# Score-based top-k row selection, cross-attention over context, scatter into the output

A Trainium2 kernel in raw Bass, and a series of changes to it. Each change is traced through the code, then its result is given.

The kernel scores 224 rows of `x` in each of 8 batches, picks the 10 best, runs 16-head cross-attention of those rows over 750 context positions, and writes the results over the chosen rows of a copy of `x`. Each engine has its own program, and semaphores order every transfer between them: sync issues most loads, gpsimd builds constants and issues the gather and scatter, tensor does the matmuls, vector does scoring, ranking and softmax statistics, and scalar does exponentials and copies. Batches 0 and 1 take a fast route through ranks and one-hot matmuls, while batches 2 to 7 go through top-k instructions and an indirect gather. Context columns and rows stream through two buffers each, `ctx_c` and `ctx_r`, which later batches reload after `logits_done` and `mix_ready`. The softmax denominators collect in `prob_sum`, whose last 32 rows gpsimd clears first, because `sum_probs` fills only 125 of its 128 rows.

## The inputs

The reference program's inputs, by name, type and shape:

~~~text
x: float32 [8, 224, 512]
ctx_1024: float32 [8, 750, 512]
L0_xattn_in_proj_w: float32 [1536, 512]
L0_xattn_in_proj_b: float32 [1536]
L0_xattn_out_w: float32 [512, 512]
L0_xattn_out_b: float32 [512]
L0_xattn_score_w: float32 [1, 512]
L0_xattn_score_b: float32 [1]
~~~

## The kernel

This version passes the check below. Parts that the changes do not touch are left out, as marked.

~~~python
from contextlib import ExitStack
import concourse.bass as bass
from concourse import mybir
F32 = mybir.dt.float32
I32 = mybir.dt.int32
U32 = mybir.dt.uint32
ALU = mybir.AluOpType
ACT = mybir.ActivationFunctionType
AX = mybir.AxisListType
B, N, D, S = 8, 224, 512, 750
HEADS, TOPK = 16, 10
DH = D // HEADS
P = 128
DT = D // P
HPT = P // DH
S_T = 6
S_P = S // S_T
BANK_T = S_T // 2
X_P = N // 2
HQ = HEADS * TOPK
GROUPS = [(0, 2), (2, B)]
GB = max(b1 - b0 for b0, b1 in GROUPS)
BQ = B * TOPK
SCALE = float(DH) ** -0.5
LOWEST = -3.4028234663852886e38
QK_STEPS = DT
HC = HPT * TOPK
QUAD = 32
CB = HQ // QUAD
QUADS = P // QUAD
QK_UNITS = 2 * QK_STEPS
WARM_WEIGHTS, WARM_SCORES, WARM_RANKS = (256,), (512,), (256, 128)
X_ROW = D + 8
LEAST = 1.401298464324817e-45
FIRST = GROUPS[0][1]
PART = 32
TILE = 64
COL_PARTS = [[(0, 2), (2, 3), (3, 4)], [(0, 1), (1, 2), (2, 4)]]
EARLY_COPIES = 5
def build(nc, x, x_lines, ctx_rows, ctx_cols, wq, wk, wv, wo, in_bias, out_b, score_row, out):
# ... lines 41 to 44 left out
    with stack:
        def sb(name, shape, dt=F32):
            return stack.enter_context(nc.sbuf_tensor(name, shape, dt))
        def ps(name, shape):
            return stack.enter_context(nc.psum_tensor(name, shape, F32))
        def sem(name):
            return stack.enter_context(nc.semaphore(name))
# ... lines 52 to 59 left out
        score_w_sb = sb("score_w_sb", [X_P, D + 1])
        score_line = sb("score_line", [1, D])
        ctx_c = [sb(f"ctx_c{n}", [P, DT, S_T, S_P]) for n in range(2)]
        ctx_r = [sb(f"ctx_r{n}", [P, S_T, D]) for n in range(2)]
# ... lines 64 to 76 left out
        parts = sb("parts", [P, D])
        head_mask = sb("head_mask", [P, HPT])
        products = [sb(f"product{j}", [X_P, D + 1]) for j in range(2)]
        scores = sb("scores", [X_P, 2, B])
        score_rest = sb("score_rest", [GB, N])
        top = sb("top", [GB, 16])
        top_idx = sb("top_idx", [GB, 16], U32)
        idx_diag = sb("idx_diag", [QUAD, QUADS - 1, QUAD])
        idx_cols = sb("idx_cols", [QUAD, QUADS - 1])
        named = [sb(f"named{j}", [P, QUAD]) for j in range(2)]
# ... lines 87 to 90 left out
        picked_T = [sb(f"picked_T{g}", [P, DT, b1 * TOPK]) for g, (b0, b1) in enumerate(GROUPS)]
        q_diag = [sb(f"q_diag{g}", [P, DT, b1 - b0, HPT, TOPK])
                  for g, (b0, b1) in enumerate(GROUPS)]
        q_sb = [sb(f"q_sb{g}", [P, DT, b1 - b0, TOPK]) for g, (b0, b1) in enumerate(GROUPS)]
# ... lines 95 to 136 left out
        x_in = [sem(f"x_in{b}") for b in range(B)]
        score_w_in, bias_in, out_b_in = sem("score_w_in"), sem("bias_in"), sem("out_b_in")
        wq_in, wk_in, wv_in, wo_in = sem("wq_in"), sem("wk_in"), sem("wv_in"), sem("wo_in")
        ctx_c_in = [sem(f"ctx_c_in{n}") for n in range(2)]
        part_cols_in = [[sem(f"part_cols_in{b}{k}") for k in range(len(COL_PARTS[b]))] for b in range(FIRST)]
        ctx_r_in = [sem(f"ctx_r_in{n}") for n in range(2)]
        consts_cleared, numbers_done, vec_consts = sem("consts_cleared"), sem("numbers_done"), sem("vec_consts")
        ident_done, edge_done, own_done, ties_done, hot_cleared = sem("ident_done"), sem("edge_done"), sem("own_done"), sem("ties_done"), sem("hot_cleared")
        regroup_done, mask_done = sem("regroup_done"), sem("mask_done")
        score_w_ps_done, score_w_done = sem("score_w_ps_done"), sem("score_w_done")
        scored, scores_T, topk_step = sem("scored"), sem("scores_T"), sem("topk_step")
        diag_done, spread_done, ranked = sem("diag_done"), sem("spread_done"), sem("ranked")
        idx_diag_done, idx_summed, idx_ready = sem("idx_diag_done"), sem("idx_summed"), sem("idx_ready")
        names_cleared, name_step = sem("names_cleared"), sem("name_step")
        hot_done, parts_ps_done = sem("hot_done"), sem("parts_ps_done")
        parts_done = [sem(f"parts_done{half}") for half in range(2)]
        gathered = sem("gathered")
        picked_T_ps, picked_T_done = [[sem(f"{name}{g}") for g in range(2)] for name in ("picked_T_ps", "picked_T_done")]
        q_ps, q_biased, q_done = sem("q_ps"), sem("q_biased"), sem("q_done")
        qk_ps, qk_done = sem("qk_ps"), sem("qk_done")
        pair_done, low_copied, high_copied = sem("pair_done"), sem("low_copied"), sem("high_copied")
        logits_done, max_step, shift_spread, shift_done = sem("logits_done"), sem("max_step"), sem("shift_spread"), sem("shift_done")
        heads_cleared, key_heads_done, key_rows_done = sem("heads_cleared"), sem("key_heads_done"), sem("key_rows_done")
        key_dot_ps, key_dot_done = sem("key_dot_ps"), sem("key_dot_done")
        heads_scaled = sem("heads_scaled")
        shifted, exp_done, sum_done = sem("shifted"), sem("exp_done"), sem("sum_done")
        sums_cleared, inv_step, inv_done = sem("sums_cleared"), sem("inv_step"), sem("inv_done")
        mix_ready = [sem(f"mix_ready{n}") for n in range(2)]
        mix_out = [sem(f"mix_out{n}") for n in range(2)]
        o_ps, o_done, y_ps, y_done = sem("o_ps"), sem("o_done"), sem("y_ps"), sem("y_done")
        y_T_ps_done = sem("y_T_ps_done")
        y_T_done = [sem(f"y_T_done{k}") for k in range(3)]
        x_copied, scattered = sem("x_copied"), sem("scattered")
        block = stack.enter_context(nc.Block())
        @block.sync
        def _(sp):
            def load_cols(b, n):
                sp.dma_start(ctx_c[n][:, :, :, :], ctx_cols[b, :, :, :, :]).then_inc(ctx_c_in[n], 16)
            def load_cols_part(b, k):
                fs = slice(*COL_PARTS[b][k])
                sp.dma_start(ctx_c[b][:, fs, :, :], ctx_cols[b, :, fs, :, :]).then_inc(part_cols_in[b][k], 16)
            def load_rows(b, n):
                sp.dma_start(ctx_r[n][:, :, :], ctx_rows[b, :, :, :]).then_inc(ctx_r_in[n], 16)
            def load_x(b0, b1):
                for b in range(b0, b1):
                    sp.dma_start(x_sb[:, b, :, :], x_lines[b, :, :, :]).then_inc(x_in[b], 16)
            def copy_x(b):
                sp.dma_start(out_pairs[:, b, :, :], x_sb[0:X_P, b, :, 0:D]).then_inc(x_copied, 16)
            load_x(0, 3)
            sp.dma_start(wq_sb[:, :, :], wq).then_inc(wq_in, 16)
            load_x(3, 4)
            sp.dma_start(wk_sb[:, :, :], wk).then_inc(wk_in, 16)
            load_x(4, 5)
            load_cols_part(0, 0)
            load_x(5, 6)
            load_cols_part(0, 1)
            load_cols_part(0, 2)
            load_x(6, 7)
            load_cols_part(1, 0)
            load_x(7, 8)
            load_cols_part(1, 1)
            load_cols_part(1, 2)
            load_rows(0, 0)
            load_rows(1, 1)
            for b in range(B):
                sp.wait_ge(x_in[b], 16)
            sp.wait_ge(logits_done, 1)
            load_cols(2, 0)
            sp.wait_ge(logits_done, 2)
            load_cols(3, 1)
            sp.wait_ge(mix_ready[1], 1)
            load_rows(2, 0)
            sp.wait_ge(mix_ready[1], 2)
            load_rows(3, 1)
            sp.dma_start(wv_sb[:, :, :], wv).then_inc(wv_in, 16)
            sp.dma_start(wo_sb[:, :, :], wo).then_inc(wo_in, 16)
            for b in range(EARLY_COPIES):
                copy_x(b)
            sp.wait_ge(logits_done, 3)
            load_cols(4, 0)
            for b in range(5, B):
                sp.wait_ge(logits_done, b - 1)
                load_cols(b, b % 2)
                sp.wait_ge(mix_ready[1], b - 2)
                load_rows(b - 1, (b - 1) % 2)
                copy_x(EARLY_COPIES + b - 5)
            sp.wait_ge(mix_ready[1], B - 2)
            load_rows(B - 1, (B - 1) % 2)
            sp.wait_ge(scattered, 16)
        @block.gpsimd
        def _(pool):
            pool.iota(row_base_i[:, :], pattern=[[0, 1]], base=GROUPS[1][0] * N, channel_multiplier=N).then_inc(numbers_done, 1)
            pool.iota(row_name_i[:, :], pattern=[[1, 2]], base=0, channel_multiplier=2).then_inc(numbers_done, 1)
            pool.iota(place_i[:, :], pattern=[[1, TOPK]], base=0, channel_multiplier=0).then_inc(numbers_done, 1)
            pool.memset(ident[:, :], 0.0).then_inc(consts_cleared, 1)
            pool.memset(score_w_sb[:, D:D + 1], 1.0).then_inc(edge_done, 1)
            pool.wait_ge(consts_cleared, 1)
            pool.affine_select(out=ident[:, :], in_=ident[:, :], compare_op=ALU.not_equal, fill=1.0,
                               base=0, pattern=[[-1, P]], channel_multiplier=1).then_inc(ident_done, 1)
            pool.memset(first_wins[:, :, :, :], -LEAST).then_inc(consts_cleared, 1)
            pool.wait_ge(consts_cleared, 2)
            for j in range(2):
                pool.affine_select(out=first_wins[:, j, :, :], in_=first_wins[:, j, :, :], compare_op=ALU.is_gt, fill=0.0,
                                   base=j, pattern=[[-1, 2], [-2, X_P]], channel_multiplier=2).then_inc(ties_done, 1)
            pool.memset(one_hot[:, :, :], 0.0).then_inc(hot_cleared, 1)
            pool.memset(own_batch[:, :, :], 0.0).then_inc(consts_cleared, 1)
            pool.memset(idx_diag[:, :, :], 0.0).then_inc(consts_cleared, 1)
            pool.wait_ge(consts_cleared, 4)
            pool.affine_select(out=own_batch[:, :, :], in_=own_batch[:, :, :], compare_op=ALU.not_equal, fill=1.0,
                               base=0, pattern=[[-1, GB], [0, TOPK]], channel_multiplier=1).then_inc(own_done, 1)
            pool.memset(idx_diag[0:1, 0, TOPK:2 * TOPK], float(N)).then_inc(own_done, 1)
            pool.memset(regroup[:, :, :], 0.0).then_inc(regroup_done, 1)
            pool.memset(head_mask[:, :], 0.0).then_inc(mask_done, 1)
            pool.memset(key_heads[:, :, :], 0.0).then_inc(heads_cleared, 1)
            for i in range(2 * FIRST):
                pool.wait_ge(regroup_done, i + 1)
                pool.affine_select(out=regroup[:, i // 2, :], in_=regroup[:, i // 2, :], compare_op=ALU.not_equal, fill=1.0,
                                   base=-PART * i, pattern=[[-1, TOPK]], channel_multiplier=1).then_inc(regroup_done, 1)
            pool.wait_ge(regroup_done, 2 * FIRST + 1)
            pool.wait_ge(mask_done, 1)
            for h in range(HPT):
                pool.memset(head_mask[h * DH:(h + 1) * DH, h:h + 1], 1.0).then_inc(mask_done, 1)
            pool.wait_ge(mask_done, 1 + HPT)
            pool.memset(named[1][:, :], 0.0).then_inc(names_cleared, 1)
            pool.wait_ge(names_cleared, 1)
            pool.memset(prob_sum[P - QUAD:P, :, :], 0.0).then_inc(sums_cleared, 1)
            pool.wait_ge(idx_ready, QUADS - 1)
            pool.indirect_dma_start(out=picked[:, :], out_offset=None, in_=x_rows,
                                    in_offset=bass.IndirectOffsetOnAxis(ap=row_idx[:, 0:1], axis=0)).then_inc(gathered, 16)
            pool.wait_ge(x_copied, 16 * B)
            pool.wait_ge(o_done, DT)
            pool.memset(pool_woken[:, :], 0.0)
            pool.wait_ge(y_done, 3)
            pool.indirect_dma_start(out=out_rows, out_offset=bass.IndirectOffsetOnAxis(ap=row_idx[:, 0:1], axis=0),
                                    in_=y_sb[:, :], in_offset=None).then_inc(scattered, 16)
        @block.scalar
        def _(act):
            act.dma_start(score_line[:, :], score_row).then_inc(score_w_in, 16)
            act.dma_start(bias_sb[:, :, :], in_bias).then_inc(bias_in, 16)
            def spread_diag():
                act.wait_ge(ident_done, 1)
                for b in range(FIRST):
                    for j in range(2):
                        act.wait_ge(scored, 2 * b + j + 1)
                        nc.scalar.activation(score_diag[2 * b + j], ident[0:X_P, 0:X_P], ACT.Identity,
                                             scale=scores[:, j, b:b + 1]).then_inc(diag_done, 1)
            def copy_parts():
                act.wait_ge(parts_ps_done, 1)
                nc.scalar.activation(parts[:, 0:D // 2], parts_ps[0], ACT.Copy).then_inc(parts_done[0], 1)
            def copy_joined():
                for half in range(2):
                    act.wait_ge(picked_T_ps[0], half + 1)
                    nc.scalar.activation(picked_T[0][:, 2 * half:2 * half + 2, :], picked_ps[half][:, 0:2 * FIRST * TOPK]
                                         .rearrange("p (t q) -> p t q", t=2), ACT.Copy).then_inc(picked_T_done[0], 1)
            def copy_gathered():
                act.wait_ge(picked_T_ps[1], 1)
                nc.scalar.activation(picked_T[1][:, :, :], gathered_ps[:, 0:DT * BQ].rearrange("p (t q) -> p t q", t=DT),
                                     ACT.Copy).then_inc(picked_T_done[1], 1)
            def copy_pairs():
                b0, b1 = GROUPS[1]
                for step in range(QK_STEPS):
                    act.wait_ge(pair_done, step + 1)
                    nc.scalar.activation(
                        qk[:, b0:b1, step, :].rearrange("p b (e r c) -> p r e b c", e=DT, r=2)[:, 0],
                        pair_ps[step % 2][0][:, 0:HQ // 2 * (b1 - b0)].rearrange("p (e b c) -> p e b c", e=DT, b=b1 - b0),
                        ACT.Copy).then_inc(low_copied, 1)
            def copy_fold():
                for step in range(QK_STEPS):
                    act.wait_ge(qk_ps, step + 1)
                    nc.scalar.activation(qk[:, 0:FIRST, step, :].rearrange("p b (e c) -> p e b c", e=DT),
                                         fold_ps[step][:, 0:HQ * FIRST].rearrange("p (e b c) -> p e b c", e=DT, b=FIRST),
                                         ACT.Copy).then_inc(qk_done, 1)
            def exponential(b, n):
                for k in range(2):
                    act.wait_ge(shifted, 2 * b + k + 1)
                    part = probs[n][:, k * BANK_T:(k + 1) * BANK_T, :]
                    nc.scalar.activation(part, part, ACT.Exp, scale=SCALE).then_inc(exp_done, 1)
            def copy_mix(b, half):
                act.wait_ge(mix_ready[half], b + 1)
                nc.scalar.activation(mix[:, 2 * half:2 * half + 2, :, b * TOPK:(b + 1) * TOPK],
                                     mix_ps[half][:, 0:2 * HQ].rearrange("p (t h q) -> p t h q", t=2, h=HEADS),
                                     ACT.Copy).then_inc(mix_out[half], 1)
            act.wait_ge(vec_consts, 1)
            nc.scalar.activation(act_woken[:, :], ones[0:16, 0:1], ACT.Identity)
            spread_diag()
            copy_parts()
            copy_joined()
            copy_fold()
            act.dma_start(out_b_sb[:, :], out_b).then_inc(out_b_in, 16)
            exponential(0, 0)
            copy_mix(0, 0)
# ... lines 328 to 339 left out
            copy_mix(B - 1, 1)
            act.wait_ge(out_b_in, 16)
            act.wait_ge(y_T_ps_done, 2)
            nc.scalar.activation(y_T[:, 2, :], y_T_ps[1], ACT.Identity, bias=out_b_sb[:, 2:3]).then_inc(y_T_done[1], 1)
            for k in range(2):
                act.wait_ge(y_ps, k + 2)
                nc.scalar.activation(y_sb[:, (2 + k) * P:(3 + k) * P], y_rows_ps[1 + k], ACT.Copy).then_inc(y_done, 1)
        @block.vector
        def _(dve):
            def copy_score_w():
                for r in range(DT):
                    dve.wait_ge(score_w_ps_done, r + 1)
                    nc.vector.tensor_copy(score_w_sb[:, r * P:(r + 1) * P], score_w_ps[r][0:X_P, 0:P]).then_inc(score_w_done, 1)
                dve.wait_ge(score_w_done, DT)
            def score(b):
                dve.wait_ge(x_in[b], 16)
                for j in range(2):
                    if b:
                        dve.wait_ge(scored, 2 * b + j - 1)
                    nc.vector.tensor_tensor_reduce(
                        out=products[j][:, :], in0=x_sb[0:X_P, b, j, 0:D + 1], in1=score_w_sb[:, :],
                        scale=1.0, scalar=0.0, op0=ALU.mult, op1=ALU.add, accum_out=scores[:, j, b:b + 1]).then_inc(scored, 1)
            def rank_rows(b):
                dve.wait_ge(spread_done, 2 * b + 2)
                dve.wait_ge(scored, 2 * b + 2)
                for j in range(2):
                    nc.vector.scalar_tensor_tensor(
                        out=ahead[2 * b + j], in0=spread_ps[b], scalar=scores[:, j, b:b + 1],
                        in1=first_wins[:, j, :, :].rearrange("p k c -> p (k c)"), op0=ALU.subtract, op1=ALU.is_gt,
                        accum_out=rank[:, j, b:b + 1]).then_inc(ranked, 1)
            def link(ins, step):
                ins.then_inc(topk_step, 1)
                dve.wait_ge(topk_step, step)
            def choose_eight():
                b0, b1 = GROUPS[1]
                nb = b1 - b0
                dve.wait_ge(scores_T, 1)
                link(nc.vector.max(top[0:nb, 0:8], scores_ps), 1)
                nc.vector.max_index(top_idx[0:nb, 0:8], top[0:nb, 0:8], scores_ps).then_inc(topk_step, 1)
                nc.vector.match_replace(score_rest[0:nb, :], top[0:nb, 0:8], scores_ps, LOWEST).then_inc(topk_step, 1)
            def choose_rest():
                b0, b1 = GROUPS[1]
                nb = b1 - b0
                dve.wait_ge(topk_step, 3)
                link(nc.vector.max(top[0:nb, 8:16], score_rest[0:nb, :]), 4)
                link(nc.vector.max_index(top_idx[0:nb, 8:16], top[0:nb, 8:16], score_rest[0:nb, :]), 5)
                dve.wait_ge(own_done, 2)
                nc.vector.scalar_tensor_tensor(
                    out=idx_diag[0:nb, :, :].rearrange("p k c -> p (k c)")[:, b0 * TOPK:b1 * TOPK].rearrange("p (b q) -> p b q", q=TOPK),
                    in0=top_idx[0:nb, 0:TOPK].unsqueeze(1).broadcast_to([nb, nb, TOPK]),
                    scalar=row_base[0:nb, 0:1], in1=own_batch[0:nb, 0:nb, :], op0=ALU.add, op1=ALU.mult)\
                    .then_inc(idx_diag_done, 1)
            def mark_rows():
                dve.wait_ge(ranked, 2 * FIRST)
                nc.vector.tensor_tensor(
                    one_hot[:, :, 0:FIRST * TOPK].rearrange("p j (b q) -> p j b q", b=FIRST),
                    rank[:, :, :].unsqueeze(3).broadcast_to([X_P, 2, FIRST, TOPK]),
                    place[:, :].unsqueeze(1).unsqueeze(1).broadcast_to([X_P, 2, FIRST, TOPK]), ALU.is_equal).then_inc(hot_done, 1)
            def copy_parts():
                dve.wait_ge(parts_ps_done, 2)
                nc.vector.tensor_copy(parts[:, D // 2:D], parts_ps[1]).then_inc(parts_done[1], 1)
            def name_first():
                dve.wait_ge(names_cleared, 1)
                cols = slice(0, FIRST * TOPK)
                nc.vector.tensor_scalar(named[0][0:X_P, cols], one_hot[:, 0, cols], row_name[:, 0:1], None, ALU.mult)\
                    .then_inc(name_step, 1)
                dve.wait_ge(name_step, 1)
                nc.vector.scalar_tensor_tensor(out=named[1][0:X_P, cols], in0=one_hot[:, 1, cols], scalar=row_name[:, 1:2],
                                               in1=named[0][0:X_P, cols], op0=ALU.mult, op1=ALU.add).then_inc(name_step, 1)
                dve.wait_ge(name_step, 2)
                nc.vector.tensor_reduce(quad_named[:, 0:1], named[1][:, :].unsqueeze(1), AX.X, ALU.add, apply_transpose=True)\
                    .then_inc(name_step, 1)
                dve.wait_ge(name_step, 3)
                for q in range(1, QUADS):
                    nc.vector.tensor_copy(quad_named[0:QUAD, q:q + 1], quad_named[q * QUAD:(q + 1) * QUAD, 0:1]).then_inc(name_step, 1)
                dve.wait_ge(name_step, 6)
                nc.vector.tensor_reduce(first_idx[:, :], quad_named[0:QUAD, :], AX.X, ALU.add).then_inc(name_step, 1)
            def move_idx():
                dve.wait_ge(idx_diag_done, 1)
                nc.vector.tensor_reduce(idx_cols[:, :], idx_diag[:, :, :], AX.X, ALU.add, apply_transpose=True).then_inc(idx_summed, 1)
                dve.wait_ge(idx_summed, 1)
                dve.wait_ge(name_step, 7)
                nc.vector.tensor_tensor(row_idx[0:QUAD, :], idx_cols[:, 0:1], first_idx[:, :], ALU.add).then_inc(idx_ready, 1)
                for k in range(1, QUADS - 1):
                    m = min(QUAD, BQ - k * QUAD)
                    nc.vector.tensor_copy(row_idx[k * QUAD:k * QUAD + m, :], idx_cols[0:m, k:k + 1]).then_inc(idx_ready, 1)
            def spread_queries(g):
                b0, b1 = GROUPS[g]
                nb = b1 - b0
                for half in range(2):
                    es = slice(2 * half, 2 * half + 2)
                    dve.wait_ge(q_ps, 2 * g + half + 1)
                    nc.vector.tensor_tensor(
                        q_sb[g][:, es, :, :], query_ps[g][half][:, 0:2 * nb * TOPK].rearrange("p (t b q) -> p t b q", t=2, b=nb),
                        bias_sb[:, 0, es].unsqueeze(2).unsqueeze(3).broadcast_to([P, 2, nb, TOPK]), ALU.add).then_inc(q_biased, 1)
                    dve.wait_ge(q_biased, 2 * g + half + 1)
                    nc.vector.tensor_tensor(
                        q_diag[g][:, es, :, :, :].rearrange("p t b h q -> p (t b) h q"),
                        q_sb[g][:, es, :, :].rearrange("p t b q -> p (t b) q").unsqueeze(2).broadcast_to([P, 2 * nb, HPT, TOPK]),
                        head_mask[:, :].unsqueeze(1).unsqueeze(3).broadcast_to([P, 2 * nb, HPT, TOPK]), ALU.mult)\
                        .then_inc(q_done, 1)
            def copy_pairs():
                b0, b1 = GROUPS[1]
                for step in range(QK_STEPS):
                    dve.wait_ge(pair_done, step + 1)
                    nc.vector.tensor_copy(
                        qk[:, b0:b1, step, :].rearrange("p b (e r c) -> p r e b c", e=DT, r=2)[:, 1],
                        pair_ps[step % 2][1][:, 0:HQ // 2 * (b1 - b0)].rearrange("p (e b c) -> p e b c", e=DT, b=b1 - b0))\
                        .then_inc(high_copied, 1)
            def spread_key_dot(g):
# ... lines 450 to 453 left out
                for e in range(DT):
                    lines = slice(e * QUAD, (e + 1) * QUAD)
                    nc.vector.tensor_tensor(
                        key_rows[:, b0:b1, e, :].rearrange("p b (h q) -> p b h q", h=HPT),
                        key_ps[g][lines, 0:nb * TOPK].rearrange("p (b q) -> p b q", b=nb).unsqueeze(2).broadcast_to([QUAD, nb, HPT, TOPK]),
                        ident[lines, e * QUAD:e * QUAD + HPT].unsqueeze(1).unsqueeze(3).broadcast_to([QUAD, nb, HPT, TOPK]), ALU.mult)\
                        .then_inc(key_rows_done, 1)
                dve.wait_ge(key_rows_done, DT * (g + 1))
                nc.vector.tensor_reduce(
                    key_dot[:, b0:b1, :].rearrange("p b k -> p (b k)"),
                    key_rows[:, b0:b1, :, :].rearrange("p b e c -> p (b e c)").rearrange("p (k c) -> p k c", c=QUAD),
                    AX.X, ALU.add, apply_transpose=True).then_inc(key_dot_done, 1)
            def tiles(n):
                return logits_ps[n][0:S_P, :, 0:BANK_T * HQ].rearrange("p k (t c) -> p k t c", t=BANK_T)
            def find_max(b, n):
                dve.wait_ge(logits_done, b + 1)
                nc.vector.tensor_reduce(col_max[0:S_P, :], tiles(n).rearrange("p k t c -> p c k t"), AX.XY, ALU.max)\
                    .then_inc(max_step, 1)
            def find_shift(b):
                at = 8 * b
                dve.wait_ge(max_step, at + 1)
                nc.vector.tensor_reduce(quad_max[:, 0, :], col_max[:, :].rearrange("p (k c) -> p k c", c=QUAD), AX.X, ALU.max,
                                        apply_transpose=True).then_inc(max_step, 1)
                dve.wait_ge(max_step, at + 2)
                for q in range(1, QUADS):
                    nc.vector.tensor_copy(quad_max[0:QUAD, q, :], quad_max[q * QUAD:(q + 1) * QUAD, 0, :]).then_inc(max_step, 1)
                dve.wait_ge(max_step, at + 5)
                nc.vector.tensor_reduce(all_max[:, :], quad_max[0:QUAD, :, :].rearrange("p q k -> p k q"), AX.X, ALU.max)\
                    .then_inc(max_step, 1)
                dve.wait_ge(key_dot_done, 1 if b < GROUPS[0][1] else 2)
                dve.wait_ge(max_step, at + 6)
                nc.vector.tensor_tensor(biased_max[:, :], all_max[:, :], key_dot[:, b, :], ALU.add).then_inc(max_step, 1)
                dve.wait_ge(max_step, at + 7)
                nc.vector.tensor_tensor(head_shift[0:QUAD, :], key_dot[:, b, :], biased_max[:, :], ALU.subtract)\
                    .then_inc(max_step, 1)
                dve.wait_ge(max_step, at + 8)
                for q in range(1, QUADS):
                    nc.vector.tensor_copy(head_shift[q * QUAD:(q + 1) * QUAD, :], head_shift[0:QUAD, :]).then_inc(shift_spread, 1)
                dve.wait_ge(shift_spread, 3 * b + 3)
                nc.vector.transpose(shift[:, :].rearrange("p (k c) -> p k c", c=QUAD),
                                    head_shift[:, :].unsqueeze(2).broadcast_to([P, CB, QUAD])).then_inc(shift_done, 1)
            def subtract_max(b, n):
                dve.wait_ge(shift_done, b + 1)
                if b >= 2:
                    dve.wait_ge(mix_ready[1], b - 1)
                for k in range(2):
                    nc.vector.tensor_tensor(
                        probs[n][:, k * BANK_T:(k + 1) * BANK_T, :], tiles(n)[:, k, :, :],
                        shift[0:S_P, :].unsqueeze(1).broadcast_to([S_P, BANK_T, HQ]), ALU.add).then_inc(shifted, 1)
            def sum_probs(b, n):
                dve.wait_ge(sums_cleared, 1)
                dve.wait_ge(exp_done, 2 * b + 2)
                nc.vector.tensor_reduce(prob_sum[0:S_P, b, :], probs[n][:, :, :].rearrange("p t c -> p c t"), AX.X, ALU.add)\
                    .then_inc(sum_done, 1)
            def invert(part, b0, b1):
                at = 7 * part
                bs = slice(b0, b1)
                dve.wait_ge(key_dot_done, 2)
                dve.wait_ge(sum_done, b1)
                nc.vector.tensor_reduce(
                    quad_sum[:, 0, bs, :].rearrange("p b k -> p (b k)"),
                    prob_sum[:, bs, :].rearrange("p b c -> p (b c)").rearrange("p (k c) -> p k c", c=QUAD),
                    AX.X, ALU.add, apply_transpose=True).then_inc(inv_step, 1)
                dve.wait_ge(inv_step, at + 1)
                for q in range(1, QUADS):
                    nc.vector.tensor_copy(quad_sum[0:QUAD, q, bs, :], quad_sum[q * QUAD:(q + 1) * QUAD, 0, bs, :])\
                        .then_inc(inv_step, 1)
                dve.wait_ge(inv_step, at + 4)
                nc.vector.tensor_reduce(all_sum[:, bs, :], quad_sum[0:QUAD, :, bs, :].rearrange("p q b k -> p b k q"), AX.X, ALU.add)\
                    .then_inc(inv_step, 1)
                dve.wait_ge(inv_step, at + 5)
                nc.vector.reciprocal(inv_all[:, bs, :], all_sum[:, bs, :]).then_inc(inv_step, 1)
                dve.wait_ge(inv_step, at + 6)
                nc.vector.transpose(inv_rows[:, bs, :].rearrange("p b c -> p (b c)").rearrange("p (k c) -> p k c", c=QUAD),
                                    inv_all[:, bs, :].rearrange("p b k -> p (b k)").unsqueeze(2)
                                    .broadcast_to([QUAD, (b1 - b0) * CB, QUAD])).then_inc(inv_step, 1)
                dve.wait_ge(inv_step, at + 7)
                for h in range(HPT):
                    nc.vector.tensor_copy(
                        inv_sum[h * DH:(h + 1) * DH, :, :].rearrange("p e (b q) -> p e b q", b=B)[:, :, bs, :],
                        inv_rows[:, bs, :].rearrange("p b (e h q) -> p h e b q", e=DT, h=HPT)[:, h]).then_inc(inv_done, 1)
            def finish_heads():
                dve.wait_ge(inv_done, 2 * HPT)
                for e in range(DT):
                    dve.wait_ge(o_ps, e + 1)
                    nc.vector.tensor_tensor(heads[:, e, :], heads_ps[e][:, 0:BQ], inv_sum[:, e, :], ALU.mult)\
                        .then_inc(heads_scaled, 1)
                    dve.wait_ge(heads_scaled, e + 1)
                    nc.vector.tensor_scalar(o_T[:, e, :], heads[:, e, :], bias_sb[:, 2, e:e + 1], None, ALU.add)\
                        .then_inc(o_done, 1)
            def finish_output():
                dve.wait_ge(out_b_in, 16)
                dve.wait_ge(y_T_ps_done, 1)
                nc.vector.tensor_tensor(y_T[:, 0:2, :], y_T_ps[0].rearrange("p (d q) -> p d q", d=2),
                                        out_b_sb[:, 0:2].unsqueeze(2).broadcast_to([P, 2, BQ]), ALU.add).then_inc(y_T_done[0], 1)
                dve.wait_ge(y_T_ps_done, 3)
                nc.vector.tensor_scalar(y_T[:, 3, :], y_T_ps[2], out_b_sb[:, 3:4], None, ALU.add).then_inc(y_T_done[2], 1)
                dve.wait_ge(y_ps, 1)
                nc.vector.tensor_copy(y_sb[:, 0:D // 2], y_rows_ps[0]).then_inc(y_done, 1)
# ... lines 553 to 571 left out
            dve.wait_ge(bias_in, 16)
            dve.wait_ge(mask_done, 1 + HPT)
            dve.wait_ge(heads_cleared, 1)
            nc.vector.tensor_tensor(key_heads[:, :, 0:HPT], bias_sb[:, 1, :].unsqueeze(2).broadcast_to([P, DT, HPT]),
                                    head_mask[:, :].unsqueeze(1).broadcast_to([P, DT, HPT]), ALU.mult).then_inc(key_heads_done, 1)
            spread_queries(0)
            score(4)
# ... lines 579 to 607 left out
        def _(pe):
            def keep_warm(widths):
                for n in widths:
                    nc.tensor.matmul(logits_ps[1][:, 1, 0:n], ones[:, :], ones[:, 0:1].broadcast_to([P, n]),
                                     start=True, stop=True)
            def spread_score_w():
                pe.wait_ge(score_w_in, 16)
                for r in range(DT):
                    nc.tensor.matmul(score_w_ps[r][0:X_P, 0:P], ones[0:1, 0:X_P], score_line[:, r * P:(r + 1) * P],
                                     start=True, stop=True).then_inc(score_w_ps_done, 1)
            def spread_scores(b):
                for j in range(2):
                    pe.wait_ge(diag_done, 2 * b + j + 1)
                    nc.tensor.matmul(spread_ps[b][:, j * X_P:(j + 1) * X_P], ones[0:X_P, 0:X_P], score_diag[2 * b + j],
                                     start=True, stop=True).then_inc(spread_done, 1)
            def transpose_scores():
                b0, b1 = GROUPS[1]
                pe.wait_ge(scored, 2 * b1)
                for j in range(2):
                    last = nc.tensor.transpose(scores_ps.rearrange("b (p j) -> b j p", j=2)[:, j],
                                               scores[:, j, b0:b1], ident[0:X_P, 0:X_P])
                last.then_inc(scores_T, 1)
            def pick_rows():
                pe.wait_ge(hot_done, 1)
                for half in range(2):
                    for b in range(FIRST):
                        for j in range(2):
                            at = (2 * b + j) * PART
                            c = half * (D // 2)
                            last = nc.tensor.matmul(parts_ps[half][at:at + PART, :],
                                                    one_hot[:, j, b * TOPK:b * TOPK + PART], x_sb[0:X_P, b, j, c:c + D // 2],
                                                    start=True, stop=True)
                    last.then_inc(parts_ps_done, 1)
            def join_rows():
                pe.wait_ge(regroup_done, 2 * FIRST + 1)
                for half in range(2):
                    pe.wait_ge(parts_done[half], 1)
                    for k in range(2):
                        t = 2 * half + k
                        for j in range(P // TILE):
                            last = nc.tensor.matmul(
                                picked_ps[half][j * TILE:(j + 1) * TILE, k * FIRST * TOPK:(k + 1) * FIRST * TOPK],
                                parts[:, t * P + j * TILE:t * P + (j + 1) * TILE],
                                regroup[:, :, :].rearrange("p b q -> p (b q)"), start=True, stop=True)
                    last.then_inc(picked_T_ps[0], 1)
            def transpose_picked():
                pe.wait_ge(gathered, 16)
                pe.wait_ge(shifted, 2)
                for t in range(DT):
                    last = nc.tensor.transpose(gathered_ps[:, t * BQ:(t + 1) * BQ], picked[:, t * P:(t + 1) * P],
                                               ident[0:BQ, 0:BQ])
                last.then_inc(picked_T_ps[1], 1)
# ... lines 660 to 689 left out
            def fold_pairs():
                w = HPT // 2 * TOPK * (GROUPS[1][1] - GROUPS[1][0])
                pe.wait_ge(q_done, 4)
                pe.wait_ge(shifted, 2 * GROUPS[0][1])
# ... lines 694 to 708 left out
            def dot_key_bias(g):
                w = TOPK * (GROUPS[g][1] - GROUPS[g][0])
                pe.wait_ge(key_heads_done, 1)
                pe.wait_ge(q_biased, 2 * g + 2)
                for e in range(DT):
                    last = nc.tensor.matmul(key_ps[g][e * QUAD:(e + 1) * QUAD, 0:w], key_heads[:, e, :],
                                            q_sb[g][:, e, :, :].rearrange("p b q -> p (b q)"), start=True, stop=True)
                last.then_inc(key_dot_ps, 1)
# ... lines 717 to 734 left out
            def logits(b, n, between):
                pe.wait_ge(ctx_c_in[n], (b // 2) * 16)
                if b >= 2:
                    pe.wait_ge(shifted, 2 * b - 2)
                for t in range(S_T):
                    for f in range(DT):
                        if t * DT + f in between:
                            between[t * DT + f]()
                        last = nc.tensor.matmul(
                            logits_ps[n][0:S_P, t // BANK_T, (t % BANK_T) * HQ:(t % BANK_T + 1) * HQ],
                            ctx_c[n][:, f, t, :], qk[:, b, f, :], start=(f == 0), stop=(f == DT - 1))
                last.then_inc(logits_done, 1)
# ... lines 747 to 763 left out
            def project_values():
                pe.wait_ge(wv_in, 16)
                pe.wait_ge(shifted, 2 * B)
                for half in range(2):
                    pe.wait_ge(mix_out[half], B)
                    for e in range(DT):
                        for t in range(2 * half, 2 * half + 2):
                            for h in range(HPT):
                                c = e * P + h * DH
                                last = nc.tensor.matmul(heads_ps[e][h * DH:(h + 1) * DH, 0:BQ], wv_sb[:, t, c:c + DH],
                                                        mix[:, t, e * HPT + h, :],
                                                        start=(t == 0), stop=(t == DT - 1), skip_group_check=True)
                        if half:
# ... lines 777 to 825 left out
def kernel(x, ctx_1024, L0_xattn_in_proj_w, L0_xattn_in_proj_b, L0_xattn_out_w, L0_xattn_out_b,
# ... lines 827 to 833 left out
    def in_major(w):
        return w.reshape(D, DT, P).transpose(2, 1, 0)
# ... lines 836 to 838 left out
    arrays = {
# ... lines 840 to 848 left out
        "out_b": np.asarray(L0_xattn_out_b).reshape(DT, P).T,
        "score_row": np.asarray(L0_xattn_score_w).reshape(1, D),
    }
    nc = bacc.Bacc("TRN2", target_bir_lowering=False, num_devices=1)
    feeds, args = {}, []
    for name, a in arrays.items():
        a = np.ascontiguousarray(a)
        feeds[name + "_dram"] = a
        args.append(nc.dram_tensor(name + "_dram", a.shape, mybir.dt.from_np(a.dtype), kind="ExternalInput").ap())
    out = nc.dram_tensor("out_dram", (B, N, D), F32, kind="ExternalOutput").ap()
# ... lines 859 to 861 left out
~~~

## The check

Each version is built for the chip and then run in the instruction-level simulator with its race detector on. The run must end, and the outputs must be finite and agree with the reference within bounds. A version can fail by a data race (a PSUM bank conflict among them), a semaphore race, a deadlock, NaN or inf, wrong values, a read of memory that it has not written, or a refusal by the build. The simulator fills memory that was never written with NaN and refuses most reads of bytes that still belong to an earlier tile.

## Change 1, to the kernel above

~~~diff
--- before.py
+++ after.py
@@ -182,13 +182,13 @@
                     sp.dma_start(x_sb[:, b, :, :], x_lines[b, :, :, :]).then_inc(x_in[b], 16)
             def copy_x(b):
                 sp.dma_start(out_pairs[:, b, :, :], x_sb[0:X_P, b, :, 0:D]).then_inc(x_copied, 16)
+            sp.dma_start(score_line[:, :], score_row).then_inc(score_w_in, 16)
             load_x(0, 3)
             sp.dma_start(wq_sb[:, :, :], wq).then_inc(wq_in, 16)
             load_x(3, 4)
             sp.dma_start(wk_sb[:, :, :], wk).then_inc(wk_in, 16)
-            load_x(4, 5)
             load_cols_part(0, 0)
-            load_x(5, 6)
+            load_x(4, 6)
             load_cols_part(0, 1)
             load_cols_part(0, 2)
             load_x(6, 7)
@@ -271,7 +271,6 @@
                                     in_=y_sb[:, :], in_offset=None).then_inc(scattered, 16)
         @block.scalar
         def _(act):
-            act.dma_start(score_line[:, :], score_row).then_inc(score_w_in, 16)
             act.dma_start(bias_sb[:, :, :], in_bias).then_inc(bias_in, 16)
             def spread_diag():
                 act.wait_ge(ident_done, 1)
~~~

The change moves the `score_line` load from the scalar queue to the head of the sync queue and issues `load_cols_part(0, 0)` before the `x` load of batch 4. Two things are to be checked: whether the wait on `score_w_in` in `spread_score_w` covers the whole `score_line` load, and whether each reader of `x_sb` and `ctx_c` waits on the semaphore of its own load, whatever the issue order.

`score_line` is one row of 512 floats. The scalar load is deleted and the sync load carries `.then_inc(score_w_in, 16)`, so a single DMA raises that semaphore, from 0 to 16. `spread_score_w` runs `pe.wait_ge(score_w_in, 16)` ahead of its four matmuls. The Trainium skill, "DMA: Bandwidth & Descriptors", states that the full 16 means all the data has landed, so the wait covers all four slices on either queue.

`load_x(4, 6)` issues the same two loads, each raising its own `x_in[b]`. `score(b)` waits `x_in[b]` at 16, and `copy_x` follows sync's loop over all eight. `pick_rows` reads batches 0 and 1 after `hot_done`, behind `ranked` and `scored`.

In `ctx_c`, the six column parts have six semaphores `part_cols_in[b][k]`, each raised by one DMA; the waits on them are among the lines left out, which the change does not touch. The whole-batch loads raise `ctx_c_in[n]`, which `logits_by_step` (for batch 2) and `logits` await at `(b // 2) * 16`: 16, 32 and 48 for batches 2, 4 and 6. No count mixes two loads in flight, so position in the queue does not enter.

Verdict: it passes the check.

Result: the version passed the check.

## Change 2, to the kernel above

~~~diff
--- before.py
+++ after.py
@@ -508,7 +508,7 @@
             def invert(part, b0, b1):
                 at = 7 * part
                 bs = slice(b0, b1)
-                dve.wait_ge(key_dot_done, 2)
+                dve.wait_ge(sums_cleared, 1)
                 dve.wait_ge(sum_done, b1)
                 nc.vector.tensor_reduce(
                     quad_sum[:, 0, bs, :].rearrange("p b k -> p (b k)"),
~~~

The change replaces the wait on `key_dot_done` in `invert` with a wait on `sums_cleared`. Two things are to be checked: whether everything that `key_dot_done` at 2 ordered before the first `tensor_reduce` of `invert` is still ordered before it, and whether all rows of `prob_sum` that this reduce reads are written and visible once `sums_cleared` and `sum_done` are reached.

`key_dot_done` is raised by the closing `tensor_reduce` of `spread_key_dot`, once per group. That reduce waits `key_rows_done` at `DT * (g + 1)`, reads `key_rows` and writes `key_dot`. The first reduce of `invert` reads `prob_sum` and writes `quad_sum`, so it takes nothing from that pair. The reader of `key_dot` is `find_shift`, and it keeps its own wait, at 1 for batches 0 and 1 and at 2 from batch 2 on. The later steps of `invert` run behind `inv_step`.

The reduce of `invert` reads all 128 rows of `prob_sum[:, bs, :]`. Gpsimd's memset writes rows 96 to 127 and raises `sums_cleared` when it completes. `sum_probs` writes rows 0 to 124, since `S_P` is 125, and raises `sum_done` once per batch.

`sum_probs` still waits `sums_cleared` at 1, so on rows 96 to 124 the zeros come first and the sums last. Rows 125 to 127 keep the zeros. `sums_cleared` at 1 with `sum_done` at `b1` therefore covers every row that is read.

Verdict: it passes the check.

Result: the version passed the check.

## Change 3, on top of change 1

~~~diff
--- before.py
+++ after.py
@@ -240,7 +240,7 @@
                                    base=j, pattern=[[-1, 2], [-2, X_P]], channel_multiplier=2).then_inc(ties_done, 1)
             pool.memset(one_hot[:, :, :], 0.0).then_inc(hot_cleared, 1)
             pool.memset(own_batch[:, :, :], 0.0).then_inc(consts_cleared, 1)
-            pool.memset(idx_diag[:, :, :], 0.0).then_inc(consts_cleared, 1)
+            pool.memset(idx_diag[:, :], 0.0).then_inc(consts_cleared, 1)
             pool.wait_ge(consts_cleared, 4)
             pool.affine_select(out=own_batch[:, :, :], in_=own_batch[:, :, :], compare_op=ALU.not_equal, fill=1.0,
                                base=0, pattern=[[-1, GB], [0, TOPK]], channel_multiplier=1).then_inc(own_done, 1)
@@ -271,6 +271,7 @@
                                     in_=y_sb[:, :], in_offset=None).then_inc(scattered, 16)
         @block.scalar
         def _(act):
+            act.dma_start(score_line[:, :], score_row).then_inc(score_w_in, 16)
             act.dma_start(bias_sb[:, :, :], in_bias).then_inc(bias_in, 16)
             def spread_diag():
                 act.wait_ge(ident_done, 1)
~~~

The change writes the `idx_diag` memset with two indices instead of three and issues a `score_line` load on the scalar queue besides the one on the sync queue. Two things are to be checked: whether `idx_diag[:, :]` names every element that `move_idx` later reduces, and whether `score_w_in` at 16 means that `score_line` has fully landed and is no longer being written when `spread_score_w` reads it.

`idx_diag` is declared `[QUAD, QUADS - 1, QUAD]`, that is 32 by 3 by 32. `idx_diag[:, :]` leaves the last dimension unindexed, and numpy-like indexing then takes it whole, so the memset covers the same 3072 elements that `move_idx` reduces. It is still the fourth increment for `pool.wait_ge(consts_cleared, 4)`. This place holds.

`score_line` now has two writers. Sync issues its load as its first instruction and scalar does the same; both write all 512 floats and both raise `score_w_in` by 16. Scalar waits on nothing before issuing, so the second write may overlap the first on a different queue.

The total becomes 32, yet `spread_score_w` waits for 16. The Trainium skill, "DMA: Bandwidth & Descriptors", says that a load using k engines gets 16 − k at once from its sequencer. With k = 1 the two loads give 30 before any byte lands; with k = 16 the count can be eight from each. Identical source bytes do not order the two writes: the second load is issued with no wait on the first, and that is the race. Besides, 16 no longer proves that either load landed.

Verdict: it fails with a data race.

Result: the version failed with a data race.

~~~text
RaceCondition: Single-core race (core 0)
WRITE(score_line) without proper synchronization with prior op WRITE(score_line) that updates score_w_in to 16, but this WRITE only waited on score_w_in >= 0. Both are SDMA packets (numbered per (queue, engine) ring, over the whole run, in the order their producers registered them): prior is packets on HWDGE queue of SP (qSPDynamicHW) engines 0 (#0 on engine 0); current is packets on HWDGE queue of Activation (qActDynamicHW) engines 0 (#0 on engine 0): different DMA queues, and nothing but a waited semaphore orders packets across queues. Remedy: wait the earlier DMA's semaphore before issuing  [cut]
[cut]
~~~

## Change 4, to the kernel above

~~~diff
--- before.py
+++ after.py
@@ -501,7 +501,6 @@
                         probs[n][:, k * BANK_T:(k + 1) * BANK_T, :], tiles(n)[:, k, :, :],
                         shift[0:S_P, :].unsqueeze(1).broadcast_to([S_P, BANK_T, HQ]), ALU.add).then_inc(shifted, 1)
             def sum_probs(b, n):
-                dve.wait_ge(sums_cleared, 1)
                 dve.wait_ge(exp_done, 2 * b + 2)
                 nc.vector.tensor_reduce(prob_sum[0:S_P, b, :], probs[n][:, :, :].rearrange("p t c -> p c t"), AX.X, ALU.add)\
                     .then_inc(sum_done, 1)
~~~

The change removes the wait on `sums_cleared` from `sum_probs`. Two things are to be checked: whether the gpsimd memset of `prob_sum[P - QUAD:P]` is ordered before the writes of `sum_probs` to the rows below `S_P` that it shares, and whether the rows from `S_P` to `P` are known to be zero when `invert` reduces `prob_sum`.

`pool.memset(prob_sum[P - QUAD:P, :, :], 0.0)` writes rows 96 to 127 for all batches and raises `sums_cleared`. `sum_probs` writes `prob_sum[0:S_P, b, :]`, rows 0 to 124, so rows 96 to 124 are written by both engines.

What `sum_probs` has left is `exp_done` at `2 * b + 2`. That count comes from scalar's `exponential`, which waits `shifted`, which vector raises behind `shift_done`. These are exponentials and shifts of logits; none is raised by the memset. Vector's wait on `names_cleared` in `name_first` covers the clear of `named[1]`, the gpsimd instruction just ahead, and its completion says nothing about the next one. The first `sum_probs` thus writes rows 96 to 124 while the memset may be outstanding, and a late memset would erase sums.

Rows 125 to 127 fare no better. `invert` opens with `key_dot_done` at 2 and `sum_done` at `b1`, both raised by vector reduces, so its reduce over 128 rows has no proof of zeros there. The double write is met first, since `sum_probs` feeds `invert`.

Verdict: it fails with a data race.

Result: the version failed with a data race.

~~~text
RaceCondition: Single-core race (core 0)
WRITE(prob_sum) without proper synchronization with prior op WRITE(prob_sum) which is Pool instruction #32, but this WRITE is only synchronized with Pool instructions through #31.
Prior Instruction I-164 :  PL Memset wait:S[names_cleared]>=1 out=[dt.float32@prob_sum_set+122880:[[1280, 32], [1, 1280]]] mode=Const constant=0  update:S[sums_cleared]++1
Current Instruction I-458 : DVE TensorReduce wait:S[exp_done]>=2 out=[dt.float32@prob_sum_set:[[1280, 125], [1, 160]]] in=[dt.float32@probs0_set:[[960, 125], [1, 160], [160, 6]]] op=AluOpType.add axis=AxisListType.X  update:S[sum_done]++1
~~~
